# A change to a kernel

A Trainium2 kernel in Tile for eight cores. Each change is traced through the code before it is run; then its result is given, and at the end why.

## The reference

~~~python
import numpy as np
import jax
import jax.numpy as jnp
def _softmax(x, axis=-1):
    return jax.nn.softmax(x, axis=axis)
def _gelu(x):
    return jax.nn.gelu(x, approximate=True)
def _silu(x):
    return jax.nn.silu(x)
def _sigmoid(x):
    return jax.nn.sigmoid(x)
def _layernorm(x, axis=-1, eps=1e-05):
    m = jnp.mean(x, axis=axis, keepdims=True)
    v = jnp.var(x, axis=axis, keepdims=True)
    return (x - m) / jnp.sqrt(v + eps)
def _scatter_add(tgt, idx, src, axis=0):
    return tgt.at[idx].add(src)
def _segment_sum(src, seg, n):
    return jax.ops.segment_sum(src, seg, n)
kernel_name = 'mk_prb_d1_jaxref_r8_989fe9'
def setup_float32(seed: int=0):
    np.random.seed(seed)
    _w = jnp.asarray
    def _L0_attn_setup():
        import jax, jax.numpy as jnp
        import numpy as np
        H = 16
        TOPK_RATIO = 0.05
        LN_EPS = 1e-05
        def _layernorm(t, gamma, beta):
            mu = t.mean(-1, keepdims=True)
            var = t.var(-1, keepdims=True)
            return (t - mu) * jax.lax.rsqrt(var + LN_EPS) * gamma + beta
        key = jax.random.key(0)
        ks = jax.random.split(key, 4)
        B, N, C = (2, 256, 128)
        x = jax.random.normal(ks[0], (B, N, C), dtype=jnp.float32)
        Wqkv = jax.random.normal(ks[1], (3 * C, C), dtype=jnp.float32) * (1.0 / np.sqrt(C))
        Wproj = jax.random.normal(ks[2], (C, C), dtype=jnp.float32) * (1.0 / np.sqrt(C))
        return {'x': x, 'Wqkv': Wqkv, 'bqkv': jnp.zeros((3 * C,), jnp.float32), 'q_gamma': jnp.ones((C // H,), jnp.float32), 'q_beta': jnp.zeros((C // H,), jnp.float32), 'k_gamma': jnp.ones((C // H,), jnp.float32), 'k_beta': jnp.zeros((C // H,), jnp.float32), 'alpha': jnp.full((H,), 0.5, jnp.float32), 'Wproj': Wproj, 'bproj': jnp.zeros((C,), jnp.float32)}
    _L0_attn_in = _L0_attn_setup()
    def _L0_ffn_setup():
        import jax, jax.numpy as jnp
        import numpy as np
        NUM_OPS, B, T, D = (8, 8, 64, 128)
        key = jax.random.key(0)
        k1, k2, k3, k4 = jax.random.split(key, 4)
        x = jax.random.normal(k1, (B, T, D), dtype=jnp.float32)
        W = jax.random.normal(k2, (NUM_OPS, D, D), dtype=jnp.float32) * 0.02
        b = jnp.zeros((NUM_OPS, D), dtype=jnp.float32)
        logits = 0.001 * jax.random.normal(k3, (NUM_OPS,), dtype=jnp.float32)
        u = jax.random.uniform(k4, (NUM_OPS,), dtype=jnp.float32, minval=1e-06, maxval=1.0 - 1e-06)
        return {'x': x, 'W': W, 'b': b, 'logits': logits, 'u': u}
    _L0_ffn_in = _L0_ffn_setup()
    _d = {'L0_attn_x': _L0_attn_in['x'], 'L0_attn_Wqkv': _L0_attn_in['Wqkv'], 'L0_attn_bqkv': _L0_attn_in['bqkv'], 'L0_attn_q_gamma': _L0_attn_in['q_gamma'], 'L0_attn_q_beta': _L0_attn_in['q_beta'], 'L0_attn_k_gamma': _L0_attn_in['k_gamma'], 'L0_attn_k_beta': _L0_attn_in['k_beta'], 'L0_attn_alpha': _L0_attn_in['alpha'], 'L0_attn_Wproj': _L0_attn_in['Wproj'], 'L0_attn_bproj': _L0_attn_in['bproj'], 'L0_ffn_W': _L0_ffn_in['W'], 'L0_ffn_b': _L0_ffn_in['b'], 'L0_ffn_logits': _L0_ffn_in['logits'], 'L0_ffn_u': _L0_ffn_in['u']}
    _x0 = _d['L0_attn_x']
    _d['L0_attn_x'] = jax.random.normal(jax.random.fold_in(jax.random.key(0), 1), (32, 256, 128), dtype=_x0.dtype)
    del _x0
    return _d
def reference_float32(L0_attn_x, L0_attn_Wqkv, L0_attn_bqkv, L0_attn_q_gamma, L0_attn_q_beta, L0_attn_k_gamma, L0_attn_k_beta, L0_attn_alpha, L0_attn_Wproj, L0_attn_bproj, L0_ffn_W, L0_ffn_b, L0_ffn_logits, L0_ffn_u):
    def _L0_attn_ref(x, Wqkv, bqkv, q_gamma, q_beta, k_gamma, k_beta, alpha, Wproj, bproj):
        import jax, jax.numpy as jnp
        import numpy as np
        H = 16
        TOPK_RATIO = 0.05
        LN_EPS = 1e-05
        def _layernorm(t, gamma, beta):
            mu = t.mean(-1, keepdims=True)
            var = t.var(-1, keepdims=True)
            return (t - mu) * jax.lax.rsqrt(var + LN_EPS) * gamma + beta
        B, N, C = x.shape
        D = C // H
        qkv = (x @ Wqkv.T + bqkv).reshape(B, N, 3, H, D).transpose(2, 0, 3, 1, 4)
        q, k, v = (qkv[0], qkv[1], qkv[2])
        q = _layernorm(q, q_gamma, q_beta)
        k = _layernorm(k, k_gamma, k_beta)
        scores = jnp.einsum('bhnd,bhmd->bhnm', q, k) / jnp.sqrt(jnp.float32(D))
        aw = jax.nn.softmax(scores, axis=-1)
        topk = max(1, int(N * TOPK_RATIO))
        kth = jax.lax.top_k(aw, topk)[0][..., -1:]
        mask = (aw >= kth).astype(aw.dtype)
        aws = aw * mask
        aws = aws / (aws.sum(-1, keepdims=True) + 1e-08)
        o_s = jnp.einsum('bhnm,bhmd->bhnd', aws, v)
        qf = jax.nn.softmax(q, axis=-1)
        kf = jax.nn.softmax(k, axis=-1)
        kv = jnp.einsum('bhnd,bhne->bhde', kf, v)
        z = jnp.einsum('bhnd,bhd->bhn', qf, kf.sum(axis=2))
        o_l = jnp.einsum('bhnd,bhde->bhne', qf, kv) / (z[..., None] + 1e-06)
        a = jax.nn.sigmoid(alpha).reshape(1, H, 1, 1)
        o = (a * o_s + (1.0 - a) * o_l).transpose(0, 2, 1, 3).reshape(B, N, C)
        return o @ Wproj.T + bproj
    def _L0_ffn_ref(x, W, b, logits, u):
        import jax, jax.numpy as jnp
        import numpy as np
        NUM_OPS, B, T, D = (8, 8, 64, 128)
        gumbel = -jnp.log(-jnp.log(u))
        idx = jnp.argmax(jax.nn.log_softmax(logits) + gumbel)
        out = jnp.einsum('btd,de->bte', x, W[idx]) + b[idx]
        return out
    x = L0_attn_x
    xn = _layernorm(x, axis=-1)
    x = x + _L0_attn_ref(xn, L0_attn_Wqkv, L0_attn_bqkv, L0_attn_q_gamma, L0_attn_q_beta, L0_attn_k_gamma, L0_attn_k_beta, L0_attn_alpha, L0_attn_Wproj, L0_attn_bproj) + _L0_ffn_ref(xn, L0_ffn_W, L0_ffn_b, L0_ffn_logits, L0_ffn_u)
    return x
_drawn_inputs = setup_float32
def setup_float32(seed=0):
    import zlib
    import numpy as np
    out = dict(_drawn_inputs(seed))
    spreads = {'L0_attn_bqkv': (0.0, 0.1),
     'L0_attn_q_gamma': (1.0, 0.2),
     'L0_attn_q_beta': (0.0, 0.1),
     'L0_attn_k_gamma': (1.0, 0.2),
     'L0_attn_k_beta': (0.0, 0.8),
     'L0_attn_alpha': (0.5, 0.6),
     'L0_attn_bproj': (0.0, 0.1),
     'L0_ffn_b': (0.0, 0.1)}
    factors = {}
    for name, (base, spread) in spreads.items():
        noise = np.random.default_rng([zlib.crc32(name.encode()), seed]).standard_normal(out[name].shape)
        drawn = base * np.exp(spread * noise) if base else spread * noise
        out[name] = jnp.asarray(drawn.astype(out[name].dtype))
    for name, factor in factors.items():
        out[name] = (out[name] * factor).astype(out[name].dtype)
    return out
def setup_inputs():
    return {k: jnp.asarray(v).astype(jnp.bfloat16) for k, v in setup_float32(0).items()}
def reference(**inputs):
    out = reference_float32(**{k: v.astype(jnp.float32) for k, v in inputs.items()})
    return jax.tree.map(lambda v: v.astype(jnp.bfloat16), out)
~~~

## The kernel

This version passes the check below.

~~~python
import numpy as np
import ml_dtypes
import concourse.bass as bass
from concourse import mybir
F32, F16, BF16, F32R = mybir.dt.float32, mybir.dt.float16, mybir.dt.bfloat16, mybir.dt.float32r
ALU = mybir.AluOpType
AF = mybir.ActivationFunctionType
AX = mybir.AxisListType
NB = 4
SCALE = 1.0 / float(np.sqrt(8.0))
EPS = 1e-5
def input_shard_spec():
    return {"L0_attn_x": (("core_a", "core_b", "hbm"), None, None)}
def kernel(tc, ins, outs):
    nc = tc.nc
    V, A, G, T, S = nc.vector, nc.scalar, nc.gpsimd, nc.tensor, nc.sync
    x, out = ins["L0_attn_x"], outs[0]
    blk = (np.arange(128)[:, None] // 8 == np.arange(128)[None, :] // 8).astype(np.float32)
    eye = np.eye(128, dtype=np.float32)
    sel = np.zeros((128, 4, 128), np.float32)
    for g in range(4):
        for j in range(4):
            for d in range(8):
                sel[32 * g + 8 * j + d, j, 32 * g + d] = 1.0
    one_rows = np.zeros((128, 1), np.float32)
    for g in range(4):
        one_rows[32 * g + 8:32 * g + 11] = 1.0
    c16 = nc.inline_tensor(np.concatenate([eye, eye - blk / 8, blk], 1).astype(np.float16), name="c16")
    cs16 = nc.inline_tensor(sel.reshape(128, 512).astype(np.float16), name="cs16")
    c32 = nc.inline_tensor(np.concatenate([one_rows, np.tile(np.arange(8, dtype=np.float32), (128, 1))], 1), name="c32")
    pad = np.zeros((128, 3, 4, 32), np.float32)
    for j in range(4):
        for a, val in enumerate((1.0, 2e-8, 1e-8)):
            pad[:, a, j, 8 * j:8 * j + 8] = val
    cbf = nc.inline_tensor(pad.reshape(128, 384).astype(ml_dtypes.bfloat16), name="cbf")
    with (
        tc.sbuf_pool(name="const", bufs=1) as cp,
        tc.sbuf_pool(name="batch", bufs=2) as bp,
        tc.sbuf_pool(name="work", bufs=4) as wp,
        tc.psum_pool(name="ps", bufs=1) as pp,
    ):
        xts = [cp.tile([128, 2, 128], BF16, name=f"xt{b}") for b in range(NB)]
        S.dma_start(out=xts[0][:], in_=x[0].rearrange("(p t) c -> p t c", t=2))
        wq = cp.tile([128, 3, 128], BF16, name="wq")
        A.dma_start(out=wq[:], in_=ins["L0_attn_Wqkv"].rearrange("(s o) c -> o s c", s=3))
        k16 = cp.tile([128, 3, 128], F16, name="k16")
        S.dma_start(out=k16[:], in_=c16[:, :].rearrange("p (a b) -> p a b", a=3))
        ident, cmat, bmask = k16[:, 0, :], k16[:, 1, :], k16[:, 2, :]
        A.preload_act_table_set("natural_log_exp_and_others")
        rw = cp.tile([1, 640], BF16, name="rw")
        off, o = {}, 0
        for nm in ("L0_attn_bqkv", "L0_attn_q_gamma", "L0_attn_k_gamma", "L0_attn_q_beta", "L0_attn_k_beta",
                   "L0_attn_alpha", "L0_attn_bproj", "L0_ffn_logits", "L0_ffn_u"):
            n = ins[nm].shape[0]
            off[nm] = (o, n)
            o += n
        def row(nm, lo=0, n=None):
            a, m = off[nm]
            return rw[0:1, a + lo:a + lo + (m if n is None else n)]
        def load_row(eng, nm):
            eng.dma_start(out=row(nm), in_=ins[nm][:].unsqueeze(0))
        load_row(S, "L0_attn_bqkv")
        bavg = cp.tile([128, 128], F32R, name="bavg")
        A.activation(bavg[:], bmask, AF.Copy, scale=0.125)
        kc32 = cp.tile([128, 9], F32, name="kc32")
        for nm in ("L0_attn_k_gamma", "L0_attn_k_beta", "L0_attn_q_gamma", "L0_attn_q_beta"):
            load_row(S, nm)
        S.dma_start(out=kc32[:], in_=c32[:, :])
        onerow, iota = kc32[:, 0:1], kc32[:, 1:9]
        ksel = cp.tile([128, 4, 128], F16, name="ksel")
        S.dma_start(out=ksel[:], in_=cs16[:, :].rearrange("p (j c) -> p j c", j=4))
        S.dma_start(out=xts[1][:], in_=x[1].rearrange("(p t) c -> p t c", t=2))
        wp_ = cp.tile([128, 128], BF16, name="wp_")
        S.dma_start(out=wp_[:], in_=ins["L0_attn_Wproj"][:, :])
        load_row(S, "L0_attn_alpha")
        onesp = cp.tile([128, 3, 4, 32], BF16, name="onesp")
        S.dma_start(out=onesp[:], in_=cbf[:, :].rearrange("p (a j c) -> p a j c", a=3, j=4))
        for nm in ("L0_ffn_logits", "L0_ffn_u", "L0_attn_bproj"):
            load_row(S, nm)
        wb = cp.tile([128, 8, 128], BF16, name="wb")
        S.dma_start(out=wb[:], in_=ins["L0_ffn_W"].rearrange("n d e -> d n e"))
        fb = cp.tile([8, 128], BF16, name="fb")
        S.dma_start(out=fb[:], in_=ins["L0_ffn_b"][:, :])
        for b in range(2, NB):
            S.dma_start(out=xts[b][:], in_=x[b].rearrange("(p t) c -> p t c", t=2))
        epst = cp.tile([128, 1], F32, name="epst")
        V.memset(epst[:], EPS)
        ones = cp.tile([1, 128], BF16, name="ones")
        V.memset(ones[:], 1.0)
        KP = [cp.tile([128, 4, 256], F16, name=f"KP{b}") for b in range(NB)]
        QP = [cp.tile([128, 4, 256], F16, name=f"QP{b}") for b in range(NB)]
        QTM = [cp.tile([128, 2, 4, 4, 32], F16, name=f"QTM{b}") for b in range(2)]
        VP = [cp.tile([128, 2, 16, 32], BF16, name=f"VP{b}") for b in range(2)]
        VS = [cp.tile([128, 2, 132], BF16, name=f"VS{b}") for b in range(2)]
        for b in range(2):
            G.memset(QTM[b][:], 0.0)
            G.memset(VP[b][:], 0.0)
            G.memset(VS[b][:], 1.0)
        pw = pp.tile([128, 512], F32, name="pw", tag="st", bufs=2)
        T.matmul(pw[:, 0:128], lhsT=wq[:, 0, :], rhs=cmat, start=True, stop=True)
        T.matmul(pw[:, 128:256], lhsT=wq[:, 1, :], rhs=cmat, start=True, stop=True)
        T.matmul(pw[:, 256:384], lhsT=wq[:, 2, :], rhs=ident, start=True, stop=True)
        pc = pp.tile([128, 16], F32, name="pc", tag="st", bufs=2)
        for i in range(2):
            T.matmul(pc[:, i:i + 1], lhsT=row("L0_attn_bqkv", 128 * i, 128), rhs=ones[0:1, 0:1], start=True, stop=True)
        wqk = cp.tile([128, 256], F16, name="wqk")
        A.copy(out=wqk[:], in_=pw[:, 0:256])
        bqk = cp.tile([128, 2], BF16, name="bqk")
        A.copy(out=bqk[:], in_=pc[:, 0:2])
        T.matmul(pc[:, 8:10], lhsT=cmat, rhs=bqk[:], start=True, stop=True)
        bqc = cp.tile([128, 2], F32, name="bqc")
        wv = cp.tile([128, 128], BF16, name="wv")
        gb = cp.tile([128, 4], F32, name="gb")
        def more_consts():
            A.copy(out=bqc[:], in_=pc[:, 8:10])
            rx = cp.tile([1, 4, 16, 8], BF16, name="rx")
            V.tensor_copy(rx[:], row("L0_attn_q_gamma", 0, 32).rearrange("p (i d) -> p i d", i=4).unsqueeze(2).to_broadcast([1, 4, 16, 8]))
            for i in range(4):
                T.matmul(pc[:, 2 + i:3 + i], lhsT=rx[0:1, i].rearrange("p a d -> p (a d)"), rhs=ones[0:1, 0:1], start=True, stop=True)
            V.tensor_copy(gb[:], pc[:, 2:6])
            A.copy(out=wv[:], in_=pw[:, 256:384])
        late = {}
        def late_consts():
            pw2 = pp.tile([128, 512], F32, name="ms", tag="ms", bufs=2)
            T.matmul(pw2[:, 0:128], lhsT=wp_[:], rhs=ident, start=True, stop=True)
            wpt = cp.tile([128, 128], BF16, name="wpt")
            A.copy(out=wpt[:], in_=pw2[:, 0:128])
            yield
            al = cp.tile([128, 6], F32, name="al")
            pa = pp.tile([128, 32], F32, name="pa", tag="ms", bufs=2)
            ax = cp.tile([1, 16, 8], BF16, name="ax")
            G.tensor_copy(ax[:], row("L0_attn_alpha").unsqueeze(2).to_broadcast([1, 16, 8]))
            T.matmul(pa[:, 0:1], lhsT=ax[:].rearrange("p a d -> p (a d)"), rhs=ones[0:1, 0:1], start=True, stop=True)
            T.matmul(pa[:, 8:16], lhsT=ones[:], rhs=row("L0_ffn_logits"), start=True, stop=True)
            T.matmul(pa[:, 16:24], lhsT=ones[:], rhs=row("L0_ffn_u"), start=True, stop=True)
            lu = cp.tile([128, 2, 8], F32, name="lu")
            A.copy(out=lu[:].rearrange("p a b -> p (a b)"), in_=pa[:, 8:24])
            alb = cp.tile([128, 1], F32, name="alb")
            A.copy(out=alb[:], in_=pa[:, 0:1])
            A.activation(al[:, 0:1], alb[:], AF.Abs)
            A.activation(al[:, 1:2], al[:, 0:1], AF.Exp, scale=-1.0)
            A.activation(al[:, 2:3], alb[:], AF.Sign)
            yield
            V.tensor_scalar(al[:, 1:2], al[:, 1:2], 1.0, None, op0=ALU.add)
            V.reciprocal(al[:, 3:4], al[:, 1:2])
            V.tensor_scalar(al[:, 3:4], al[:, 3:4], -0.5, None, op0=ALU.add)
            V.tensor_tensor(al[:, 3:4], al[:, 3:4], al[:, 2:3], op=ALU.mult)
            V.tensor_scalar(al[:, 4:5], al[:, 3:4], 0.5, None, op0=ALU.add)
            V.tensor_scalar(al[:, 5:6], al[:, 3:4], -1.0, 0.5, op0=ALU.mult, op1=ALU.add)
            late.update(wpt=wpt, a=al[:, 4:5], na=al[:, 5:6])
            yield
            lm = cp.tile([128, 8], F32, name="lm")
            V.max(out=lm[:], in_=lu[:, 0, :])
            el = cp.tile([128, 8], F32, name="el")
            A.activation(el[:], lu[:, 0, :], AF.Exp, bias=lm[:, 0:1], scale=-1.0)
            lnu = cp.tile([128, 8], F32, name="lnu")
            A.activation(lnu[:], lu[:, 1, :], AF.Ln)
            yield
            sc = cp.tile([128, 8], F32, name="sc")
            V.tensor_tensor(sc[:], el[:], lnu[:], op=ALU.mult)
            sm = cp.tile([128, 8], F32, name="sm")
            V.max(out=sm[:], in_=sc[:])
            si = cp.tile([128, 8], mybir.dt.uint32, name="si")
            V.max_index(out=si[:], in_max=sm[:], in_values=sc[:])
            sif = cp.tile([128, 1], F32, name="sif")
            V.tensor_copy(sif[:], si[:, 0:1])
            oh = cp.tile([128, 8], F32, name="oh")
            V.tensor_scalar(oh[:], iota, sif[:], None, op0=ALU.is_equal)
            oh16 = cp.tile([128, 8], F16, name="oh16")
            V.tensor_scalar(oh16[:], iota, sif[:], None, op0=ALU.is_equal)
            yield
            po = pp.tile([8, 128], F16, name="po", tag="ms", bufs=2)
            T.transpose(po[:], oh16[:], ident)
            ohT = cp.tile([8, 128], BF16, name="ohT")
            A.copy(out=ohT[:], in_=po[:])
            wsel = cp.tile([128, 128], F32, name="wsel")
            wtmp = cp.tile([128, 128], F32, name="wtmp")
            G.tensor_scalar(wsel[:], wb[:, 0, :], oh[:, 0:1], 1.0, op0=ALU.mult, op1=ALU.mult)
            for i in range(1, 8):
                yield
                G.tensor_scalar(wtmp[:], wb[:, i, :], oh[:, i:i + 1], 1.0, op0=ALU.mult, op1=ALU.mult)
                G.tensor_tensor(wsel[:], wsel[:], wtmp[:], op=ALU.add)
            wf = cp.tile([128, 128], BF16, name="wf")
            G.tensor_copy(wf[:], wsel[:])
            late.update(wf=wf, ohT=ohT)
        st = {}
        every = [cp.tile([128, 8, 256], BF16, name=f"every{b}") for b in range(NB)]
        def prologue(b):
            s = st[b] = {}
            xt = xts[b]
            E0 = b == 0
            bs = bp.tile([128, 2, 6], F32, name="bs")
            mv = bp.tile([128, 2, 2], F32, name="mv")
            for t in range(2):
                V.bn_stats(out=bs[:, t, :], in_=xt[:, t, :])
            for t in range(2):
                V.bn_aggr(out=mv[:, t, :], in_=bs[:, t, :])
            yield
            rs = bp.tile([128, 2], F32, name="rs")
            A.activation(rs[:], mv[:, :, 1], AF.Ln, bias=epst[:])
            A.activation(rs[:], rs[:], AF.Exp, scale=-0.5)
            yield
            nm = bp.tile([128, 2], F32, name="nm")
            V.scalar_tensor_tensor(nm[:], mv[:, :, 0], -1.0, rs[:], op0=ALU.mult, op1=ALU.mult)
            xn = bp.tile([128, 2, 128], F16, name="xn")
            for t in range(2):
                V.tensor_scalar(xn[:, t, :], xt[:, t, :], rs[:, t:t + 1], nm[:, t:t + 1], op0=ALU.mult, op1=ALU.add)
            yield
            pt = pp.tile([128, 2, 128], F16, name="pt", tag="ms", bufs=2)
            xnT = s["xnT"] = bp.tile([128, 256], F16, name="xnT", bufs=4)
            for t in range(2):
                T.transpose(pt[:, t, :], xn[:, t, :], ident)
            A.copy(out=xnT[:], in_=pt[:])
            yield
            pq = pp.tile([128, 2, 256], F32, name="pq", tag="ms", bufs=2)
            sq = bp.tile([128, 2, 256], F32R, name="sq")
            for i in (1, 0):
                T.matmul(pq[:, i, :], lhsT=wqk[:, 128 * i:128 * i + 128], rhs=xnT[:], start=True, stop=True)
            for i in (1, 0):
                A.activation(sq[:, i, :], pq[:, i, :], AF.Square, bias=bqc[:, i:i + 1])
            yield
            rq = bp.tile([128, 2, 256], F32, name="rq")
            pv = pp.tile([128, 2, 256], F32, name="pv", tag="ms", bufs=2)
            for i in (1, 0):
                T.matmul(pv[:, i, :], lhsT=bavg[:], rhs=sq[:, i, :], start=True, stop=True)
            if E0:
                for i in (1, 0):
                    A.activation(rq[:, i, :], pv[:, i, :], AF.Ln, bias=epst[:])
                    A.activation(rq[:, i, :], rq[:, i, :], AF.Exp, scale=-0.5)
            else:
                A.activation(rq[:], pv[:], AF.Ln, bias=epst[:])
                A.activation(rq[:], rq[:], AF.Exp, scale=-0.5)
            yield
            yield
            qn = bp.tile([128, 2, 256], F32, name="qn")
            qk = bp.tile([128, 2, 256], F16, name="qk")
            for i in (1, 0):
                V.scalar_tensor_tensor(qn[:, i, :], pq[:, i, :], bqc[:, i:i + 1], rq[:, i, :], op0=ALU.add, op1=ALU.mult)
                (V if E0 else G).tensor_scalar(qk[:, i, :], qn[:, i, :], gb[:, i:i + 1], gb[:, 2 + i:3 + i], op0=ALU.mult, op1=ALU.add)
            yield
            def pad_out(i, jj):
                pz = pp.tile([128, 2, 256], F32, name="pz", tag="ms", bufs=2)
                for j2 in range(2):
                    T.matmul(pz[:, j2, :], lhsT=ksel[:, 2 * jj + j2, :], rhs=qk[:, i, :], start=True, stop=True)
                dst = (KP if i else QP)[b][:, 2 * jj:2 * jj + 2, :]
                if i:
                    A.activation(dst, pz[:], AF.Identity, bias=onerow)
                elif E0 and jj == 0:
                    V.tensor_copy(dst, pz[:])
                else:
                    A.copy(out=dst, in_=pz[:])
            if E0:
                pad_out(1, 0)
                pad_out(0, 0)
                yield
                pad_out(1, 1)
                pad_out(0, 1)
            else:
                pad_out(1, 0)
                pad_out(1, 1)
                yield
                pad_out(0, 0)
                pad_out(0, 1)
            yield
            ptk = pp.tile([128, 2, 2, 128], F16, name="ptk", tag="ms", bufs=2)
            for t in range(2):
                for i in range(2):
                    T.transpose(ptk[:, t, i, :], qk[:, i, 128 * t:128 * t + 128], ident)
            qtm = QTM[b % 2]
            for t in range(2):
                A.copy(out=qtm[:, t, :, :, 0:8].rearrange("p j g d -> p g j d"),
                       in_=ptk[:, t, 0, :].rearrange("p (g j d) -> p g j d", g=4, j=4))
            yield
            mx = bp.tile([128, 64], F32, name="mx")
            tk = ptk[:].rearrange("p t i (h d) -> p (t i h) d", d=8)
            V.tensor_reduce(mx[:], tk, axis=AX.X, op=ALU.max)
            ls = bp.tile([128, 64, 8], F16, name="ls")
            V.tensor_tensor(ls[:], tk, mx[:].unsqueeze(2).to_broadcast([128, 64, 8]), op=ALU.subtract)
            pvv = pp.tile([128, 2, 128], F32, name="pvv", tag="ms", bufs=2)
            for t in range(2):
                T.matmul(pvv[:, t, :], lhsT=xnT[:, 128 * t:128 * t + 128], rhs=wv[:], start=True, stop=False)
                T.matmul(pvv[:, t, :], lhsT=ones[:], rhs=row("L0_attn_bqkv", 256, 128), start=False, stop=True)
            vs, vp = VS[b % 2], VP[b % 2]
            A.copy(out=vs[:, :, 0:128], in_=pvv[:])
            yield
            ex = bp.tile([128, 2, 2, 128], F16, name="ex")
            A.activation(ex[:], ls[:].rearrange("p (t i h) d -> p t i (h d)", t=2, i=2), AF.Exp)
            for t in range(2):
                a = vp[:, t]
                dst = bass.AP(a.tensor, a.offset, [list(a.ap[0]), [128, 4], [40, 4], [1, 8]])
                G.tensor_copy(dst, vs[:, t, 0:128].rearrange("p (g j d) -> p g j d", g=4, j=4))
            yield
            sk = bp.tile([128, 2, 16], F32, name="sk")
            V.tensor_reduce(sk[:], ex[:, :, 1, :].rearrange("p t (h d) -> p t h d", d=8), axis=AX.X, op=ALU.add)
            V.reciprocal(sk[:], sk[:])
            kf = bp.tile([128, 2, 16, 8], F16, name="kf")
            for t in range(2):
                G.tensor_tensor(kf[:, t], ex[:, t, 1, :].rearrange("p (h d) -> p h d", d=8),
                                sk[:, t, :].unsqueeze(2).to_broadcast([128, 16, 8]), op=ALU.mult)
            pe = pp.tile([128, 2, 128], F16, name="pe", tag="ms", bufs=2)
            for t in range(2):
                T.transpose(pe[:, t, :], ex[:, t, 0, :], ident)
            eqT = bp.tile([128, 256], F16, name="eqT")
            A.copy(out=eqT[:], in_=pe[:])
            yield
            pkv = pp.tile([128, 132], F32, name="pkv", tag="ms", bufs=2)
            for t in range(2):
                T.matmul(pkv[:, 0:129], lhsT=kf[:, t].rearrange("p h d -> p (h d)"), rhs=vs[:, t, 0:129], start=(t == 0), stop=(t == 1))
            yield
            kvb = bp.tile([128, 128], BF16, name="kvb")
            ks = bp.tile([128, 1], F32, name="ks")
            ksb = bp.tile([128, 128], F16, name="ksb")
            V.tensor_scalar(ks[:], pkv[:, 128:129], 1e-6, None, op0=ALU.add)
            V.tensor_tensor(kvb[:], pkv[:, 0:128], bmask, op=ALU.mult)
            V.tensor_scalar(ksb[:], bmask, ks[:], None, op0=ALU.mult)
            yield
            pl = pp.tile([128, 2, 256], F32, name="pl", tag="ms", bufs=2)
            T.matmul(pl[:, 0, :], lhsT=kvb[:], rhs=eqT[:], start=True, stop=True)
            T.matmul(pl[:, 1, :], lhsT=ksb[:], rhs=eqT[:], start=True, stop=True)
            rl = bp.tile([128, 256], F32, name="rl")
            A.activation(rl[:], pl[:, 1, :], AF.Ln)
            A.activation(rl[:], rl[:], AF.Exp, scale=-1.0)
            yield
            ol = s["ol"] = bp.tile([128, 256], F32, name="ol", bufs=3)
            V.scalar_tensor_tensor(ol[:], pl[:, 0, :], late["na"], rl[:], op0=ALU.mult, op1=ALU.mult)
        U = {}
        NU = 4 * NB
        NH = 4 * NU
        def scores(n):
            u, g = divmod(n, 4)
            b, j = divmod(u, 4)
            qp, kp = QP[b], KP[b]
            if g == 0:
                U[u] = dict(m8=wp.tile([128, 2, 4, 16], F32, name="m8"), es={})
            ps = U[u]["ps", g] = pp.tile([128, 2, 256], F32, name="sc", tag="sc", bufs=2)
            for t in range(2):
                T.matmul(ps[:, t, :], lhsT=qp[32 * g:32 * g + 8, j, 128 * t:128 * t + 128],
                         rhs=kp[32 * g:32 * g + 8, j, :], start=True, stop=True)
                yield
        def topk(n):
            u, g = divmod(n, 4)
            ps, m8 = U[u].pop(("ps", g)), U[u]["m8"]
            s2 = wp.tile([128, 2, 256], F32, name="s2")
            for t in range(2):
                V.max(out=m8[:, t, g, 0:8], in_=ps[:, t, :])
            for t in range(2):
                V.match_replace(out=s2[:, t, :], in_to_replace=m8[:, t, g, 0:8], in_values=ps[:, t, :], imm_value=-3.0e38)
            for t in range(2):
                V.max(out=m8[:, t, g, 8:16], in_=s2[:, t, :])
        def stats(u, g0=0, g1=4, eng=None):
            eng = eng or G
            b, j = divmod(u, 4)
            m8, qtm = U[u]["m8"], QTM[b % 2]
            v1, v12, v13 = m8[:, :, g0:g1, 0], m8[:, :, g0:g1, 11], m8[:, :, g0:g1, 12]
            q8, q9, q10 = (qtm[:, :, j, g0:g1, r] for r in (8, 9, 10))
            mg = wp.tile([128, 2, g1 - g0], F32, name="mg")
            A.activation(mg[:], v1, AF.Abs, scale=4e-6)
            eng.tensor_scalar(q8, v1, -1.0, 1.0, op0=ALU.mult, op1=ALU.mult)
            w = wp.tile([128, 2, g1 - g0], F32, name="w")
            eng.tensor_tensor(w[:], v12, v13, op=ALU.add)
            eng.tensor_scalar(w[:], w[:], -0.5, 0.0, op0=ALU.mult, op1=ALU.add)
            eng.tensor_tensor(w[:], w[:], mg[:], op=ALU.add)
            eng.tensor_tensor(w[:], w[:], q8, op=ALU.subtract)
            eng.tensor_copy(q9, w[:])
            eng.tensor_tensor(q10, w[:], q9, op=ALU.subtract)
        def stats_t(u, g0=0, g1=4):
            b, j = divmod(u, 4)
            qtm = QTM[b % 2]
            lo, hi = 32 * g0, 32 * g1
            pqa = pp.tile([128, 2, 128], F16, name="pqa", tag="pqa", bufs=1)
            for t in range(2):
                T.transpose(pqa[lo:hi, t, :], qtm[:, t, j, g0:g1].rearrange("p g r -> p (g r)"), ident)
            if g0 == 0:
                U[u]["qa"] = wp.tile([128, 256], F16, name="qa", bufs=3)
            A.copy(out=U[u]["qa"][lo:hi, :], in_=pqa[lo:hi].rearrange("p t n -> p (t n)"))
        def wexp(n):
            u, g = divmod(n, 4)
            b, j = divmod(u, 4)
            kp, qa = KP[b], U[u]["qa"]
            pE = pp.tile([128, 2, 256], F32, name="st", tag="st", bufs=2)
            for mh in range(2):
                T.matmul(pE[:, mh, :], lhsT=kp[32 * g:32 * g + 9, j, 128 * mh:128 * mh + 128],
                         rhs=qa[32 * g:32 * g + 9, :], start=True, stop=True)
                yield
            e = wp.tile([128, 2, 256], F16, name="e", bufs=16)
            A.activation(e[:], pE[:], AF.Exp, scale=SCALE)
            U[u]["es"][g] = [e]
        def wsel_(n, on_dve):
            u, g = divmod(n, 4)
            b, j = divmod(u, 4)
            kp, qa = KP[b], U[u]["qa"]
            pT = pp.tile([128, 2, 256], F32, name="st", tag="st", bufs=2)
            for mh in range(2):
                T.matmul(pT[:, mh, :], lhsT=kp[32 * g:32 * g + 11, j, 128 * mh:128 * mh + 128],
                         rhs=qa[32 * g:32 * g + 11, :], start=True, stop=True)
                yield
            em = wp.tile([128, 2, 256], F16, name="em", bufs=12)
            e = U[u]["es"][g][0]
            if on_dve:
                V.scalar_tensor_tensor(em[:], pT[:], 0.0, e[:], op0=ALU.is_ge, op1=ALU.mult)
            else:
                sg = wp.tile([128, 2, 256], F16, name="sg", bufs=6)
                A.activation(sg[:], pT[:], AF.Sign)
                G.tensor_tensor(em[:], e[:], sg[:], op=ALU.mult)
            U[u]["es"][g] += [em, on_dve]
        def interleave(*gens):
            gens = list(gens)
            while gens:
                for gen in list(gens):
                    if next(gen, 1) is not None:
                        gens.remove(gen)
        def av_mm(u, mh, heads=range(4)):
            b, j = divmod(u, 4)
            if "av" not in st[b]:
                st[b]["av"] = pp.tile([128, 2, 256], F32, name="av", tag="av", bufs=1)
            av, es = st[b]["av"], U[u]["es"]
            both = (("v", 0, 0), ("v", 1, 0), (0, 0, 1), (0, 1, 1), (1, 0, 1))
            kept = (("v", 1, 0), (0, 1, 1), (2, 0, 1))
            for k in range(5):
                for g in heads:
                    plan = kept if es[g][2] else both
                    if k >= len(plan):
                        continue
                    which, src, slot = plan[k]
                    lhsT = VP[b % 2][:, mh, 4 * g + j, :] if which == "v" else onesp[:, which, j, :]
                    last = j == 3 and mh == 1 and (k == len(plan) - 1 or (slot == 0 and plan[k + 1][2] == 1))
                    T.matmul(av[32 * g:32 * g + 32, slot, :], lhsT=lhsT, rhs=es[g][src][:, mh, :],
                             start=(j == 0 and mh == 0 and k == 0), stop=last, skip_group_check=True)
        def epilogue(b, cc):
            s = st[b]
            av = s["av"]
            tail = b == NB - 1
            pf = pp.tile([128, 2, 128], F32, name="pf", tag="pqa", bufs=1)
            def proj_pre():
                for t in range(2):
                    T.matmul(pf[:, t, :], lhsT=s["xnT"][:, 128 * t:128 * t + 128], rhs=late["wf"][:], start=(t == 0), stop=False, skip_group_check=True)
                    T.matmul(pf[:, t, :], lhsT=ident, rhs=xts[b][:, t, :], start=False, stop=False, skip_group_check=True)
                    T.matmul(pf[:, t, :], lhsT=late["ohT"][:], rhs=fb[:], start=False, stop=False, skip_group_check=True)
                    T.matmul(pf[:, t, :], lhsT=ones[:], rhs=row("L0_attn_bproj"), start=False, stop=False, skip_group_check=True)
            if tail:
                proj_pre()
                yield
            rd = bp.tile([128, 256], F32, name="rd")
            A.activation(rd[:], av[:, 1, :], AF.Ln)
            A.activation(rd[:], rd[:], AF.Exp, scale=-1.0)
            yield
            o1 = bp.tile([128, 256], F32, name="o1")
            V.scalar_tensor_tensor(o1[:], av[:, 0, :], late["a"], rd[:], op0=ALU.mult, op1=ALU.mult)
            oT = bp.tile([128, 256], BF16, name="oT")
            (V if tail else G).tensor_tensor(oT[:], o1[:], s["ol"][:], op=ALU.add)
            yield
            if not tail:
                proj_pre()
            for t in range(2):
                T.matmul(pf[:, t, :], lhsT=oT[:, 128 * t:128 * t + 128], rhs=late["wpt"][:], start=False, stop=True, skip_group_check=True)
            fin = bp.tile([128, 2, 128], BF16, name="fin")
            A.copy(out=fin[:], in_=pf[:])
            cc.remote_dma_broadcast_einops(every[b][:], fin[:].rearrange("p t c -> p (t c)"), remote_sem=cc.sems[b], repeat="R p f -> S p R f")
            cc.wait_inc(cc.sems[b], 16, acquire=[every[b][:]])
            S.dma_start(out=out.rearrange("(r b) (p t) c -> b p r (t c)", b=NB, t=2)[b], in_=every[b][:])
        LU = NU - 1
        ND = 4 * LU - 3
        e_at, t_at = {}, {}
        for n in range(4 * LU - 4):
            e_at.setdefault(n + 6, []).append(n)
            t_at.setdefault(n + 8, []).append(n)
        n0 = 4 * LU - 4
        e_at.setdefault(n0 + 6, []).extend([n0, n0 + 1])
        e_at.setdefault(n0 + 7, []).extend([n0 + 2, n0 + 3])
        t_at.setdefault(n0 + 7, []).append(n0)
        with (
            tc.manual_schedule(),
            tc.collective(replica_groups=[list(range(8))], shared_outs=[e[:] for e in every], sems=NB) as cc,
        ):
            pro0 = prologue(0)
            for k in range(9):
                next(pro0)
                if k == 3:
                    more_consts()
            gens = [pro0, late_consts()]
            interleave(scores(0))
            for i in range(NH):
                u, g = divmod(i, 4)
                work = [scores(i + 1)] if i + 1 < NH else []
                es, ts = e_at.get(i, []), t_at.get(i, [])
                interleave(*work, *[wexp(n) for n in es[:1]], *[wsel_(n, False) for n in ts[:1]])
                interleave(*[wexp(n) for n in es[1:]])
                interleave(*[wsel_(n, False) for n in ts[1:]])
                topk(i)
                if g == 0 and u:
                    stats(u - 1)
                if g == 1 and u:
                    stats_t(u - 1)
                if u == LU and g == 1:
                    stats(u, 0, 2)
                k = i - 13
                if k >= 0 and k % 4 in (0, 1):
                    av_mm(k // 4, k % 4)
                    if k % 16 == 13:
                        gens.append(epilogue(k // 16, cc))
                        continue
                if i % 16 == 2 and i // 16 + 1 < NB:
                    gens.append(prologue(i // 16 + 1))
                for gen in list(gens):
                    for _ in range(2 if i < 4 else 1):
                        if next(gen, 1) is not None:
                            gens.remove(gen)
                            break
            for gen in gens:
                for _ in gen:
                    pass
            stats(LU, 2, 4, V)
            av_mm(LU - 2, 0)
            av_mm(LU - 2, 1)
            stats_t(LU, 0, 2)
            for n in (n0 + 1, n0 + 2, n0 + 3):
                interleave(wsel_(n, True))
            interleave(wexp(n0 + 4))
            interleave(wsel_(n0 + 4, True))
            stats_t(LU, 2, 4)
            interleave(wexp(n0 + 5))
            interleave(wsel_(n0 + 5, True))
            av_mm(LU - 1, 0)
            av_mm(LU - 1, 1)
            epi = epilogue(NB - 1, cc)
            next(epi)
            for n in (n0 + 6, n0 + 7):
                interleave(wexp(n))
                interleave(wsel_(n, True))
            for hs in ((0, 1), (2, 3)):
                for mh in range(2):
                    av_mm(LU, mh, hs)
            for _ in epi:
                pass
~~~

## The check

Each version is built for the chip and then run in the instruction-level simulator with its race detector on. The run must end, and the outputs must be finite and agree with the reference within bounds. A version can fail by a data race, a semaphore race, a deadlock, NaN or inf, wrong values, a read of memory that it has not written, or a refusal by the build. The simulator fills memory that was never written with NaN and refuses most reads of bytes that still belong to an earlier tile. Tile gives a tile its slot at its first write; tiles of one tag take their slots in the order in which the code first writes them, while other ready work may be reordered; a deadlock over slots is found when the kernel is built. The race detector takes semaphore waits and drains, with what follows from them, as order. Queue order serves between TensorE's matmuls and transposes, except in the row-tile case below; on another engine it does not order a compute instruction's write after an earlier compute instruction's read, whatever the distance. It also counts as data races, when nothing orders them, two engines on one PSUM bank and 32-partition quadrant, reads included; two matmuls from different row tiles of one tiling mode into one bank and quadrant; and two Pool instructions in which different Q7 cores both read or both write the same 16 partitions, the cores being counted from each operand's start partition. A wait on an engine's compute instruction covers its earlier compute instructions. Most reads of SBUF or PSUM bytes last written under another tensor's name are refused, padding included.

## Change 1, to the kernel above

~~~diff
--- before.py
+++ after.py
@@ -22,11 +22,14 @@
         for j in range(4):
             for d in range(8):
                 sel[32 * g + 8 * j + d, j, 32 * g + d] = 1.0
+    selq = sel.copy()
+    for g in range(4):
+        selq[:, :, 32 * g + 16:32 * g + 24] = sel[:, :, 32 * g:32 * g + 8]
     one_rows = np.zeros((128, 1), np.float32)
     for g in range(4):
         one_rows[32 * g + 8:32 * g + 11] = 1.0
     c16 = nc.inline_tensor(np.concatenate([eye, eye - blk / 8, blk], 1).astype(np.float16), name="c16")
-    cs16 = nc.inline_tensor(sel.reshape(128, 512).astype(np.float16), name="cs16")
+    cs16 = nc.inline_tensor(np.stack([sel, selq], 1).reshape(128, 1024).astype(np.float16), name="cs16")
     c32 = nc.inline_tensor(np.concatenate([one_rows, np.tile(np.arange(8, dtype=np.float32), (128, 1))], 1), name="c32")
     pad = np.zeros((128, 3, 4, 32), np.float32)
     for j in range(4):
@@ -67,8 +70,8 @@
             load_row(S, nm)
         S.dma_start(out=kc32[:], in_=c32[:, :])
         onerow, iota = kc32[:, 0:1], kc32[:, 1:9]
-        ksel = cp.tile([128, 4, 128], F16, name="ksel")
-        S.dma_start(out=ksel[:], in_=cs16[:, :].rearrange("p (j c) -> p j c", j=4))
+        ksel = cp.tile([128, 2, 4, 128], F16, name="ksel")
+        S.dma_start(out=ksel[:], in_=cs16[:, :].rearrange("p (a j c) -> p a j c", a=2, j=4))
         S.dma_start(out=xts[1][:], in_=x[1].rearrange("(p t) c -> p t c", t=2))
         wp_ = cp.tile([128, 128], BF16, name="wp_")
         S.dma_start(out=wp_[:], in_=ins["L0_attn_Wproj"][:, :])
@@ -92,7 +95,22 @@
         QTM = [cp.tile([128, 2, 4, 4, 32], F16, name=f"QTM{b}") for b in range(2)]
         VP = [cp.tile([128, 2, 16, 32], BF16, name=f"VP{b}") for b in range(2)]
         VS = [cp.tile([128, 2, 132], BF16, name=f"VS{b}") for b in range(2)]
+        KE = [[cp.tile([128, 4, 256], F16, name=f"KE{b}{g}") for g in range(4)] for b in range(2)]
+        KT = [[cp.tile([128, 4, 256], F16, name=f"KT{b}{g}") for g in range(4)] for b in range(2)]
+        KD = [[cp.tile([128, 4, 128], F16, name=f"KD{b}{g}") for g in range(4)] for b in range(2)]
+        KN = [cp.tile([128, 4, 128], F16, name=f"KN{b}") for b in range(2)]
+        B8 = [cp.tile([128, 2, 4, 9], F32, name=f"B8{b}") for b in range(3)]
+        for t_ in B8:
+            V.memset(t_[:], 3.0e38)
+        idr = cp.tile([128, 2, 128], F32R, name="idr")
+        for i, c in enumerate((1.0, -1.0)):
+            A.activation(idr[:, i, :], ident, AF.Copy, scale=c)
+        def zero(t_):
+            G.memset(t_[:].rearrange("p j n -> p (j n)").bitcast(F32), 0.0)
         for b in range(2):
+            for ts_ in (KE, KD, KT):
+                for t_ in ts_[b]:
+                    zero(t_)
             G.memset(QTM[b][:], 0.0)
             G.memset(VP[b][:], 0.0)
             G.memset(VS[b][:], 1.0)
@@ -241,7 +259,7 @@
             def pad_out(i, jj):
                 pz = pp.tile([128, 2, 256], F32, name="pz", tag="ms", bufs=2)
                 for j2 in range(2):
-                    T.matmul(pz[:, j2, :], lhsT=ksel[:, 2 * jj + j2, :], rhs=qk[:, i, :], start=True, stop=True)
+                    T.matmul(pz[:, j2, :], lhsT=ksel[:, 1 - i, 2 * jj + j2, :], rhs=qk[:, i, :], start=True, stop=True)
                 dst = (KP if i else QP)[b][:, 2 * jj:2 * jj + 2, :]
                 if i:
                     A.activation(dst, pz[:], AF.Identity, bias=onerow)
@@ -249,18 +267,32 @@
                     V.tensor_copy(dst, pz[:])
                 else:
                     A.copy(out=dst, in_=pz[:])
+            def spread():
+                for g in range(4):
+                    lo = 32 * g
+                    S.dma_start(out=KD[b % 2][g][lo:lo + 8], in_=KP[b][lo:lo + 8, :, 128:256])
+                    S.dma_start(out=KD[b % 2][g][lo + 16:lo + 24], in_=KN[b % 2][lo:lo + 8])
+                    S.dma_start(out=KE[b % 2][g][lo:lo + 9], in_=KP[b][lo:lo + 9])
+                for g in range(4):
+                    lo = 32 * g
+                    S.dma_start(out=KT[b % 2][g][lo:lo + 11], in_=KP[b][lo:lo + 11])
             if E0:
                 pad_out(1, 0)
+                V.tensor_scalar(KN[0][:, 0:2, :], KP[0][:, 0:2, 0:128], -1.0, None, op0=ALU.mult)
                 pad_out(0, 0)
                 yield
                 pad_out(1, 1)
+                V.tensor_scalar(KN[0][:, 2:4, :], KP[0][:, 2:4, 0:128], -1.0, None, op0=ALU.mult)
                 pad_out(0, 1)
+                spread()
             else:
                 pad_out(1, 0)
                 pad_out(1, 1)
+                G.tensor_scalar(KN[b % 2][:], KP[b][:, :, 0:128], -1.0, 1.0, op0=ALU.mult, op1=ALU.mult)
                 yield
                 pad_out(0, 0)
                 pad_out(0, 1)
+                spread()
             yield
             ptk = pp.tile([128, 2, 2, 128], F16, name="ptk", tag="ms", bufs=2)
             for t in range(2):
@@ -326,32 +358,78 @@
         U = {}
         NU = 4 * NB
         NH = 4 * NU
+        def diff(n, cnt=2):
+            if n < 8 and cnt == 2:
+                diff(n, 1)
+                diff(n + 1, 1)
+                return
+            pd = pp.tile([128, 2, 2, 128], F32, name="dd", tag="dd", bufs=1)
+            for k in range(cnt):
+                u, g = divmod(n + k, 4)
+                b, j = divmod(u, 4)
+                lo = 32 * g
+                for t in range(2):
+                    q = QP[b][:, j, 128 * t:128 * t + 128]
+                    if cnt == 1:
+                        T.matmul(pd[:, k, t, :], lhsT=q[lo:lo + 8], rhs=KP[b][lo:lo + 8, j, 128:256], start=True, stop=False, skip_group_check=True)
+                        T.matmul(pd[:, k, t, :], lhsT=q[lo:lo + 8], rhs=KN[b][lo:lo + 8, j, :], start=False, stop=True, skip_group_check=True)
+                    else:
+                        T.matmul(pd[:, k, t, :], lhsT=q, rhs=KD[b % 2][g][:, j, :], start=True, stop=True, skip_group_check=True)
+            r = wp.tile([128, cnt, 2, 128], F32R, name=f"r{cnt}", bufs=4)
+            A.activation(r[:], pd[:, 0:cnt], AF.Relu)
+            for k in range(cnt):
+                U["r", n + k] = r[:, k]
         def scores(n):
             u, g = divmod(n, 4)
             b, j = divmod(u, 4)
-            qp, kp = QP[b], KP[b]
+            lo = 32 * g
             if g == 0:
                 U[u] = dict(m8=wp.tile([128, 2, 4, 16], F32, name="m8"), es={})
             ps = U[u]["ps", g] = pp.tile([128, 2, 256], F32, name="sc", tag="sc", bufs=2)
             for t in range(2):
-                T.matmul(ps[:, t, :], lhsT=qp[32 * g:32 * g + 8, j, 128 * t:128 * t + 128],
-                         rhs=kp[32 * g:32 * g + 8, j, :], start=True, stop=True)
-                yield
-        def topk(n):
+                q = QP[b][:, j, 128 * t:128 * t + 128]
+                if u < 2:
+                    T.matmul(ps[:, t, :], lhsT=q[lo:lo + 8], rhs=KP[b][lo:lo + 8, j, :], start=True, stop=False, skip_group_check=True)
+                else:
+                    T.matmul(ps[:, t, :], lhsT=q, rhs=KE[b % 2][g][:, j, :], start=True, stop=False, skip_group_check=True)
+            r = U.pop(("r", n))
+            for i in range(2):
+                T.matmul(ps[:, :, 128 * i:128 * i + 128], lhsT=idr[:, i, :], rhs=r, start=False, stop=True, skip_group_check=True)
+        def topk(n, mid1=None, mid2=None):
             u, g = divmod(n, 4)
-            ps, m8 = U[u].pop(("ps", g)), U[u]["m8"]
-            s2 = wp.tile([128, 2, 256], F32, name="s2")
-            for t in range(2):
-                V.max(out=m8[:, t, g, 0:8], in_=ps[:, t, :])
-            for t in range(2):
-                V.match_replace(out=s2[:, t, :], in_to_replace=m8[:, t, g, 0:8], in_values=ps[:, t, :], imm_value=-3.0e38)
+            ps, m8, b8 = U[u].pop(("ps", g)), U[u]["m8"], B8[u % 3]
+            s2 = wp.tile([128, 2, 128], F32, name="s2")
+            for t in range(2):
+                V.max(out=m8[:, t, g, 0:8], in_=ps[:, t, 0:128])
+            for t in range(2):
+                V.match_replace(out=s2[:, t, :], in_to_replace=m8[:, t, g, 0:8], in_values=ps[:, t, 0:128], imm_value=-3.0e38)
+            if mid1:
+                mid1()
+            for t in range(2):
+                V.max(out=b8[:, t, g, 1:9], in_=ps[:, t, 128:256])
+            if mid2:
+                mid2()
             for t in range(2):
                 V.max(out=m8[:, t, g, 8:16], in_=s2[:, t, :])
+        def merge(u, g0=0, g1=4):
+            n = g1 - g0
+            m8, b8 = U[u]["m8"][:], B8[u % 3][:]
+            mn = wp.tile([128, 2, n, 2, 7], F32, name="mn")
+            for t in range(2):
+                av = bass.AP(m8.tensor, m8.offset + 64 * t + 16 * g0 + 11, [list(m8.ap[0]), [16, n], [1, 2], [-1, 7]])
+                bv = bass.AP(b8.tensor, b8.offset + 36 * t + 9 * g0, [list(b8.ap[0]), [9, n], [0, 2], [1, 7]])
+                V.tensor_tensor(mn[:, t], av, bv, op=ALU.min)
+            U[u]["mn", g0] = mn
+        def merge2(u, g0=0, g1=4):
+            vw = wp.tile([128, 2, g1 - g0, 2], F32, name="vw")
+            V.tensor_reduce(vw[:], U[u].pop(("mn", g0))[:], axis=AX.X, op=ALU.max)
+            U[u]["vw", g0] = vw
         def stats(u, g0=0, g1=4, eng=None):
             eng = eng or G
             b, j = divmod(u, 4)
             m8, qtm = U[u]["m8"], QTM[b % 2]
-            v1, v12, v13 = m8[:, :, g0:g1, 0], m8[:, :, g0:g1, 11], m8[:, :, g0:g1, 12]
+            vw = U[u].pop(("vw", g0))
+            v1, v12, v13 = m8[:, :, g0:g1, 0], vw[:, :, :, 0], vw[:, :, :, 1]
             q8, q9, q10 = (qtm[:, :, j, g0:g1, r] for r in (8, 9, 10))
             mg = wp.tile([128, 2, g1 - g0], F32, name="mg")
             A.activation(mg[:], v1, AF.Abs, scale=4e-6)
@@ -367,33 +445,34 @@
             b, j = divmod(u, 4)
             qtm = QTM[b % 2]
             lo, hi = 32 * g0, 32 * g1
-            pqa = pp.tile([128, 2, 128], F16, name="pqa", tag="pqa", bufs=1)
+            pqa = pp.tile([128, 2, 128], F16, name="pqa", tag="st", bufs=2)
             for t in range(2):
                 T.transpose(pqa[lo:hi, t, :], qtm[:, t, j, g0:g1].rearrange("p g r -> p (g r)"), ident)
             if g0 == 0:
                 U[u]["qa"] = wp.tile([128, 256], F16, name="qa", bufs=3)
             A.copy(out=U[u]["qa"][lo:hi, :], in_=pqa[lo:hi].rearrange("p t n -> p (t n)"))
+        def keys(n, rows):
+            u, g = divmod(n, 4)
+            b, j = divmod(u, 4)
+            qa = U[u]["qa"]
+            if u == NU - 1:
+                return KP[b][32 * g:32 * g + rows, j, :], qa[32 * g:32 * g + rows, :]
+            return (KE if rows == 9 else KT)[b % 2][g][:, j, :], qa[:]
         def wexp(n):
             u, g = divmod(n, 4)
-            b, j = divmod(u, 4)
-            kp, qa = KP[b], U[u]["qa"]
+            kp, qa = keys(n, 9)
             pE = pp.tile([128, 2, 256], F32, name="st", tag="st", bufs=2)
             for mh in range(2):
-                T.matmul(pE[:, mh, :], lhsT=kp[32 * g:32 * g + 9, j, 128 * mh:128 * mh + 128],
-                         rhs=qa[32 * g:32 * g + 9, :], start=True, stop=True)
-                yield
+                T.matmul(pE[:, mh, :], lhsT=kp[:, 128 * mh:128 * mh + 128], rhs=qa, start=True, stop=True)
             e = wp.tile([128, 2, 256], F16, name="e", bufs=16)
             A.activation(e[:], pE[:], AF.Exp, scale=SCALE)
             U[u]["es"][g] = [e]
         def wsel_(n, on_dve):
             u, g = divmod(n, 4)
-            b, j = divmod(u, 4)
-            kp, qa = KP[b], U[u]["qa"]
+            kp, qa = keys(n, 11)
             pT = pp.tile([128, 2, 256], F32, name="st", tag="st", bufs=2)
             for mh in range(2):
-                T.matmul(pT[:, mh, :], lhsT=kp[32 * g:32 * g + 11, j, 128 * mh:128 * mh + 128],
-                         rhs=qa[32 * g:32 * g + 11, :], start=True, stop=True)
-                yield
+                T.matmul(pT[:, mh, :], lhsT=kp[:, 128 * mh:128 * mh + 128], rhs=qa, start=True, stop=True)
             em = wp.tile([128, 2, 256], F16, name="em", bufs=12)
             e = U[u]["es"][g][0]
             if on_dve:
@@ -403,12 +482,6 @@
                 A.activation(sg[:], pT[:], AF.Sign)
                 G.tensor_tensor(em[:], e[:], sg[:], op=ALU.mult)
             U[u]["es"][g] += [em, on_dve]
-        def interleave(*gens):
-            gens = list(gens)
-            while gens:
-                for gen in list(gens):
-                    if next(gen, 1) is not None:
-                        gens.remove(gen)
         def av_mm(u, mh, heads=range(4)):
             b, j = divmod(u, 4)
             if "av" not in st[b]:
@@ -430,8 +503,10 @@
             s = st[b]
             av = s["av"]
             tail = b == NB - 1
-            pf = pp.tile([128, 2, 128], F32, name="pf", tag="pqa", bufs=1)
+            pf = None
             def proj_pre():
+                nonlocal pf
+                pf = pp.tile([128, 2, 128], F32, name="pf", tag="sc" if tail else "st", bufs=2)
                 for t in range(2):
                     T.matmul(pf[:, t, :], lhsT=s["xnT"][:, 128 * t:128 * t + 128], rhs=late["wf"][:], start=(t == 0), stop=False, skip_group_check=True)
                     T.matmul(pf[:, t, :], lhsT=ident, rhs=xts[b][:, t, :], start=False, stop=False, skip_group_check=True)
@@ -478,21 +553,29 @@
                 if k == 3:
                     more_consts()
             gens = [pro0, late_consts()]
-            interleave(scores(0))
+            diff(0)
+            diff(2)
+            scores(0)
             for i in range(NH):
                 u, g = divmod(i, 4)
-                work = [scores(i + 1)] if i + 1 < NH else []
-                es, ts = e_at.get(i, []), t_at.get(i, [])
-                interleave(*work, *[wexp(n) for n in es[:1]], *[wsel_(n, False) for n in ts[:1]])
-                interleave(*[wexp(n) for n in es[1:]])
-                interleave(*[wsel_(n, False) for n in ts[1:]])
-                topk(i)
+                if i + 1 < NH:
+                    scores(i + 1)
+                if i % 2 and i + 4 < NH:
+                    diff(i + 3)
                 if g == 0 and u:
+                    topk(i, lambda: merge(u - 1), lambda: merge2(u - 1))
                     stats(u - 1)
+                elif u == LU and g == 2:
+                    topk(i, lambda: merge(u, 0, 2), lambda: merge2(u, 0, 2))
+                    stats(u, 0, 2)
+                else:
+                    topk(i)
+                for n in e_at.get(i, []):
+                    wexp(n)
+                for n in t_at.get(i, []):
+                    wsel_(n, False)
                 if g == 1 and u:
                     stats_t(u - 1)
-                if u == LU and g == 1:
-                    stats(u, 0, 2)
                 k = i - 13
                 if k >= 0 and k % 4 in (0, 1):
                     av_mm(k // 4, k % 4)
@@ -509,24 +592,26 @@
             for gen in gens:
                 for _ in gen:
                     pass
+            merge(LU, 2, 4)
+            merge2(LU, 2, 4)
             stats(LU, 2, 4, V)
             av_mm(LU - 2, 0)
             av_mm(LU - 2, 1)
             stats_t(LU, 0, 2)
             for n in (n0 + 1, n0 + 2, n0 + 3):
-                interleave(wsel_(n, True))
-            interleave(wexp(n0 + 4))
-            interleave(wsel_(n0 + 4, True))
+                wsel_(n, True)
+            wexp(n0 + 4)
+            wsel_(n0 + 4, True)
             stats_t(LU, 2, 4)
-            interleave(wexp(n0 + 5))
-            interleave(wsel_(n0 + 5, True))
+            wexp(n0 + 5)
+            wsel_(n0 + 5, True)
             av_mm(LU - 1, 0)
             av_mm(LU - 1, 1)
             epi = epilogue(NB - 1, cc)
             next(epi)
             for n in (n0 + 6, n0 + 7):
-                interleave(wexp(n))
-                interleave(wsel_(n, True))
+                wexp(n)
+                wsel_(n, True)
             for hs in ((0, 1), (2, 3)):
                 for mh in range(2):
                     av_mm(LU, mh, hs)
~~~

### Trace

1. The hunks in order.
- `selq` copies each head's eight columns to columns 32g+16..32g+23. `cs16` grows to 1024 columns and `ksel` to `[128, 2, 4, 128]`.
- New constants are `KE`, `KT`, `KD`, `KN`, `B8` and `idr`, with Pool zeroing of KE, KD and KT.
- `pad_out` uses `ksel[:, 1 - i, ...]`; `KN` holds the negated first 128 keys; `spread()` fills KD, KE and KT by DMA.
- New `diff` has PSUM tag `dd`, one bank, and tile `r` in F32R.
- `scores` adds two matmuls through `idr`.
- `topk` works on halves; `merge` and `merge2` give v12 and v13.
- `pqa` and `pf` move to tags `st` and `sc`; `keys` picks the operands; `interleave` goes, and the main loop is reordered.

2. PSUM space: `st` 2, `ms` 2, `sc` 2, `av` 1 and `dd` 1 make eight banks, which is all of them. `pd` is 2·2·128·4 = 2048 bytes, one bank. `ps` is 2·256·4 = 2048 bytes, one bank holding both t halves. This fits exactly.

3. SBUF: KE and KT add 8·2048 bytes each, KD 8·1024 and KN 2·1024, about 42 KiB. `every` is 16 KiB, KP with QP 16 KiB, `e` 16 KiB and `em` 12 KiB. No near-limit total appears.

4. Do the padded operands compute the right thing? QP rows 32g..+7 and 32g+16..+23 hold q of head 4g+j. KD has k[128:256] at lo..lo+7 and `KN`, minus k[0:128], at lo+16..lo+23, with zeros elsewhere. The full-height product is therefore S2−S1 for head g alone. In KE row lo+8 is one, but QP row lo+8 is zero because `sel` has no such column, so the scores are not shifted. For `wexp`, the qa row 8 meets that one. The remaining rows of qa meet zeros, and qa is written on all 128 partitions by `stats_t`. Correct.

5. Are KE, KD and KT written before use? `zero` covers every partition through an F32 view, then DMAs overwrite rows of the same tiles. Batch 1's prologue joins at i=2, takes two steps at i=2 and 3, then one each, so its tenth step, the one with `spread()`, falls near i=9. The first `diff(16)` comes at i=13. Batch 2 joins at i=18, reaches `spread()` at i=27, and `diff(32)` comes at i=29. Batch 3 spreads at i=43 against `diff(48)` at i=45. Overwriting KT[0] at i=27 follows its last batch-0 use, n=15, at i=23. The emission order is sound, and the framework makes the waits.

6. Is the order-statistic algebra right? With a = max and b = min of key pairs, the k-th largest is the maximum over i of min(a[k−i], b[i]), with b[0] = 3e38. In `merge`, offset 11 with `[1, 2]` and `[-1, 7]` reads a indices 11−i and 12−i. The strides 64/16 fit m8 and 36/9 fit B8. Every b has a partner a at least as large, so i ≤ 6 is enough for ranks 12 and 13. B8 slot 0 is set by `V.memset(t_[:], 3.0e38)`, and slots 1..8 by `V.max`. The method is right provided the bank really holds max and min.

7. Does the bank hold them? First `diff`: for each (k, t) in the cnt=1 form, `start=True` is followed at once by `start=False` on the same columns, and only then does the next start come. A later start clears bits that are no longer needed. For cnt=2 nothing accumulates. `r` = relu(S2−S1) is correct.

8. Now `scores(0)`. The loop issues for t=0: `T.matmul(ps[:, 0, :], ..., start=True, stop=False, ...)`, which writes columns 0..255 and sets their bits. For t=1 it issues `T.matmul(ps[:, 1, :], ..., start=True, ...)`. Both lie in one 2 KiB bank and cover all four quadrants. The Trainium skill's PSUM page states that a `first_mm` matmul clears the written bits of the whole 2 KiB bank on the quadrants it writes, not only of its output columns. After t=1 the bits for columns 0..255 are therefore clear, data intact, and those for 256..511 are set.

9. Then `T.matmul(ps[:, :, 128 * i:128 * i + 128], lhsT=idr[:, i, :], rhs=r, start=False, ...)` runs for i = 0 and 1. For t=0 the bit is clear, so the output overwrites: `ps[:, 0, 0:128]` = r and `ps[:, 0, 128:256]` = −r. S is lost for the first query half. For t=1 the sum is as intended: max and min.

10. Could the clearing be narrower in the simulator than the rule says? The passing `av_mm` starts only slot 0, with `start=(j == 0 and mh == 0 and k == 0)` taken with slot 0's first plan entry, and slot 1 always has `start=False`. In the single-buffered `av` bank, batch 1's slot 1 would add onto batch 0's denominators unless that start cleared slot 1's bits. So the passing kernel itself depends on bank-wide clearing, and the simulator follows those bits. `skip_group_check=True` silences the check on open groups, so a refusal is not to be expected.

11. Effect: in every unit, middle (`u` ≥ 2, the KE branch, same flags) and last alike, t=0 has v1 = max of r, and thresholds taken from pair differences instead of scores. The row selection is then wrong for half the queries.

12. Is it finite? `e` is exp of (S − v1)·0.354; a displaced v1 on scores of order ten stays below float16's 65504. If a row keeps nothing, the 2e-8 term of `onesp` keeps the logarithm's input positive on the `both` path. The result stays finite.

13. Remaining places. `idr` and `r` are both F32R, as matmul operands. `merge` reads two SBUF inputs that start at partition 0. For u < 2 a `ps` tile gets one row tile, then a full-height matmul, and the next tile in its bank waits for the `topk` reads, so no two row tiles of one mode meet there unordered. In `diff(n, 1)` each `dd` tile holds one head, and the next tile waits for the Relu. Tail `pf` in `sc` comes after all `topk` reads. Nothing here fails earlier.

14. Weighing: the lost scores in step 9 are certain on every schedule, because TensorE writes in order. No race, hang or refusal was found ahead of it. The forecast is finite but wrong outputs for half the token rows, through a wrong top-k threshold.

Verdict before the run: it gives wrong values (chance of passing: 4 in 100).

### Result

The version gave wrong values.

~~~text
AssertionError: relative error 1.614530e-01 > 2e-2
assert 0.16145301932260311 < 0.02
~~~

## Trying a fix

Steps 8 and 9 found it: the relative error 0.16145301932260311 against 2e-2 is the top-k selection going wrong after the second `start=True` in `scores` cleared the first query half's bits. The repair tried here starts each bank once, in both branches.

~~~diff
--- before.py
+++ after.py
@@ -390,7 +390,7 @@
                 q = QP[b][:, j, 128 * t:128 * t + 128]
                 if u < 2:
-                    T.matmul(ps[:, t, :], lhsT=q[lo:lo + 8], rhs=KP[b][lo:lo + 8, j, :], start=True, stop=False, skip_group_check=True)
+                    T.matmul(ps[:, t, :], lhsT=q[lo:lo + 8], rhs=KP[b][lo:lo + 8, j, :], start=(t == 0), stop=False, skip_group_check=True)
                 else:
-                    T.matmul(ps[:, t, :], lhsT=q, rhs=KE[b % 2][g][:, j, :], start=True, stop=False, skip_group_check=True)
+                    T.matmul(ps[:, t, :], lhsT=q, rhs=KE[b % 2][g][:, j, :], start=(t == 0), stop=False, skip_group_check=True)
             r = U.pop(("r", n))
             for i in range(2):
~~~

The t=0 matmul writes all 128 partitions, so its start clears the whole bank. The t=1 matmul then overwrites clear bits, and both `idr` matmuls add to scores in both halves. No tile, slot or dependency changes, and PSUM stays at eight banks. The remaining risk is rounding of `r` in F32R, which could shift a threshold between close scores, or a second value fault that the large error hid. Chance of passing: 90 in 100.

The patched version passed the check.

The run confirms that the two start flags were the only fault the check meets: the doubts over F32R rounding of `r` and over a second value fault did not come true in the simulator, though the patched version was not run on a chip. The patch cures the fault, adds no order and gives up no part of the change. The code shows no other place to mend.

## Why change 1 failed

What decides the case is the rule that step 8 takes from the Trainium skill's PSUM page: a start clears written bits over the whole bank on the quadrants written. Before the change these lines were protected because each `scores` matmul was a whole group, `start=True, stop=True`, so no later matmul needed its bits. The page reports the rule as measured on trn2 and raising no error, so a chip would give wrong numbers too.

The trace in hindsight. The forecast was right. Step 8 decided it, with step 9 drawing the consequence. Step 5 miscounts two iterations: the `continue` after `gens.append(epilogue(k // 16, cc))` skips the generators at i=26 and i=42, so batches 2 and 3 reach `spread()` at i=28 and i=44, not 27 and 43. That still precedes `diff(32)` at i=29 and `diff(48)` at i=45, so its conclusion stands. Step 12's finiteness rested on an estimate, "scores of order ten"; the message, a finite relative error, bears out the outcome. The patched version changes only the two start flags, so what steps 5, 6 and 13 cleared (spread timing, merge algebra, row tiles, `pf` in `sc`) raised no failure in the simulator. No second fault showed.

To carry over. When a change turns single matmuls sharing a PSUM bank into accumulation groups, list every start flag in issue order per bank and quadrant: a second start before the first group's last accumulating matmul makes that group's next matmul overwrite.
